# Free-slot semaphores given an initial credit in the second attention layer and the MLP, with their waits renumbered

A Trainium2 kernel in raw Bass, reviewed for correctness before it was run.

## The reference

~~~python
import numpy as np
import jax
import jax.numpy as jnp
def _softmax(x, axis=-1):
    return jax.nn.softmax(x, axis=axis)
def _gelu(x):
    return jax.nn.gelu(x, approximate=True)
def _silu(x):
    return jax.nn.silu(x)
def _sigmoid(x):
    return jax.nn.sigmoid(x)
def _layernorm(x, axis=-1, eps=1e-05):
    m = jnp.mean(x, axis=axis, keepdims=True)
    v = jnp.var(x, axis=axis, keepdims=True)
    return (x - m) / jnp.sqrt(v + eps)
def _scatter_add(tgt, idx, src, axis=0):
    return tgt.at[idx].add(src)
def _segment_sum(src, seg, n):
    return jax.ops.segment_sum(src, seg, n)
kernel_name = 'mk_xattn_seq_d2_seqx_r4_1b2e32'
def setup_inputs(seed: int=0):
    np.random.seed(seed)
    _w = jnp.asarray
    def _rec_inputs():
        import jax
        import jax.numpy as jnp
        _rk = jax.random.key(seed)
        x = -0.0005146 + 1 * jax.random.normal(jax.random.fold_in(_rk, 1), (16, 128, 512), jnp.float32)
        _lenS = 128 - jax.random.randint(jax.random.fold_in(_rk, 7), (16,), 0, max(1, 128 // 4) + 1, jnp.int32)
        _lenS2 = 128 - jax.random.randint(jax.random.fold_in(_rk, 8), (16,), 0, max(1, 128 // 4) + 1, jnp.int32)
        _ctx_2048P = jax.random.normal(jax.random.fold_in(_rk, 11), (16, 16, 512), jnp.float32)
        _ctx_2048c = jax.random.dirichlet(jax.random.fold_in(_rk, 511), 0.3 * jnp.ones((16,), jnp.float32), (16, 128))
        _ctx_2048t = jnp.einsum('bsk,bkd->bsd', _ctx_2048c, _ctx_2048P)
        _ctx_2048t = _ctx_2048t * jax.lax.rsqrt(jnp.mean(jnp.square(_ctx_2048t)) + 1e-12) * 0.953939
        ctx_2048 = -0.000392918 + 0.999932 * (_ctx_2048t + 0.3 * jax.random.normal(jax.random.fold_in(_rk, 611), (16, 128, 512), jnp.float32))
        _validS = jnp.arange(128)[None, :] < _lenS[:, None]
        _validS2 = jnp.arange(128)[None, :] < _lenS2[:, None]
        _causal = jnp.tril(jnp.ones((128, 128), dtype=bool))
        mask_BxS2_ik0 = jnp.where(jnp.broadcast_to(_validS2[:, :], (16, 128)), 0, 1).astype(jnp.int32)
        mask_Bx1xSxS2_ff0 = jnp.where(jnp.ones((16, 1, 128, 128), dtype=bool), 0.0, -1000000000.0).astype(jnp.float32)
        return (x, ctx_2048, mask_BxS2_ik0, mask_Bx1xSxS2_ff0)
    x, ctx_2048, mask_BxS2_ik0, mask_Bx1xSxS2_ff0 = _rec_inputs()
    def _L0_xattn_setup():
        import jax, jax.numpy as jnp
        import numpy as np
        B, P, K, H, NH = (4, 512, 64, 512, 16)
        DH = H // NH
        EPS = 1e-06
        def rmsnorm(x, w):
            var = jnp.mean(jnp.square(x), axis=-1, keepdims=True)
            return x * jax.lax.rsqrt(var + EPS) * w
        key = jax.random.key(seed)
        ks = jax.random.split(key, 12)
        s = 0.02
        return {'x': jax.random.normal(ks[0], (B, P, H), jnp.float32), 'latents': jax.random.normal(ks[1], (B, K, H), jnp.float32), 'attention_mask': jax.random.randint(ks[2], (B, P), 0, 2, jnp.int32), 'q_w': s * jax.random.normal(ks[3], (H, H), jnp.float32), 'q_b': jnp.zeros((H,), jnp.float32), 'kv_w': s * jax.random.normal(ks[4], (H, 2 * H), jnp.float32), 'kv_b': jnp.zeros((2 * H,), jnp.float32), 'out_w': s * jax.random.normal(ks[5], (H, H), jnp.float32), 'out_b': jnp.zeros((H,), jnp.float32), 'postnorm_w': jnp.ones((H,), jnp.float32), 'mlp_w1': s * jax.random.normal(ks[6], (H, 4 * H), jnp.float32), 'mlp_b1': jnp.zeros((4 * H,), jnp.float32), 'mlp_w2': s * jax.random.normal(ks[7], (4 * H, H), jnp.float32), 'mlp_b2': jnp.zeros((H,), jnp.float32)}
    _L0_xattn_all = _L0_xattn_setup()
    _L0_xattn_in = {k: v for k, v in _L0_xattn_all.items() if k in ('q_w', 'q_b', 'kv_w', 'kv_b', 'out_w', 'out_b', 'postnorm_w', 'mlp_w1', 'mlp_b1', 'mlp_w2', 'mlp_b2')}
    del _L0_xattn_all
    def _L1_xattn_setup():
        import jax, jax.numpy as jnp
        import numpy as np
        H = 512
        NH = 32
        KVH = 8
        HD = H // NH
        GROUPS = NH // KVH
        EPS = 1e-06
        B, L, S = (4, 256, 256)
        def _gqa_forward(hidden_state, encoder_hidden_state, encoder_attention_mask, Wq, bq, Wk, bk, Wv, bv, Wo, bo, gamma, beta):
            b, l, _ = hidden_state.shape
            s = encoder_hidden_state.shape[1]
            q = hidden_state @ Wq + bq
            k = encoder_hidden_state @ Wk + bk
            v = encoder_hidden_state @ Wv + bv
            q = q.reshape(b, l, KVH, GROUPS, HD).transpose(0, 2, 3, 1, 4)
            k = k.reshape(b, s, KVH, HD).transpose(0, 2, 1, 3)
            v = v.reshape(b, s, KVH, HD).transpose(0, 2, 1, 3)
            scale = 1.0 / jnp.sqrt(jnp.asarray(HD, q.dtype))
            scores = jnp.einsum('bkgld,bksd->bkgls', q, k) * scale
            scores = scores + encoder_attention_mask[:, :, None, :, :]
            attn = jax.nn.softmax(scores, axis=-1)
            out = jnp.einsum('bkgls,bksd->bkgld', attn, v)
            out = out.transpose(0, 3, 1, 2, 4).reshape(b, l, H)
            out = out @ Wo + bo
            x = out + hidden_state
            mu = jnp.mean(x, axis=-1, keepdims=True)
            var = jnp.var(x, axis=-1, keepdims=True)
            return (x - mu) * jax.lax.rsqrt(var + EPS) * gamma + beta
        key = jax.random.key(seed)
        ks = jax.random.split(key, 12)
        sd = 0.02
        return {'hidden_state': jax.random.normal(ks[0], (B, L, H), jnp.float32), 'encoder_hidden_state': jax.random.normal(ks[1], (B, S, H), jnp.float32), 'encoder_attention_mask': jnp.zeros((B, 1, L, S), jnp.float32), 'Wq': jax.random.normal(ks[2], (H, H), jnp.float32) * sd, 'bq': jnp.zeros((H,), jnp.float32), 'Wk': jax.random.normal(ks[3], (H, KVH * HD), jnp.float32) * sd, 'bk': jnp.zeros((KVH * HD,), jnp.float32), 'Wv': jax.random.normal(ks[4], (H, KVH * HD), jnp.float32) * sd, 'bv': jnp.zeros((KVH * HD,), jnp.float32), 'Wo': jax.random.normal(ks[5], (H, H), jnp.float32) * sd, 'bo': jnp.zeros((H,), jnp.float32), 'gamma': jnp.ones((H,), jnp.float32), 'beta': jnp.zeros((H,), jnp.float32)}
    _L1_xattn_all = _L1_xattn_setup()
    _L1_xattn_in = {k: v for k, v in _L1_xattn_all.items() if k in ('Wq', 'bq', 'Wk', 'bk', 'Wv', 'bv', 'Wo', 'bo', 'gamma', 'beta')}
    del _L1_xattn_all
    return {'x': x, 'ctx_2048': ctx_2048, 'mask_BxS2_ik0': mask_BxS2_ik0, 'mask_Bx1xSxS2_ff0': mask_Bx1xSxS2_ff0, 'L0_xattn_q_w': _L0_xattn_in['q_w'], 'L0_xattn_q_b': _L0_xattn_in['q_b'], 'L0_xattn_kv_w': _L0_xattn_in['kv_w'], 'L0_xattn_kv_b': _L0_xattn_in['kv_b'], 'L0_xattn_out_w': _L0_xattn_in['out_w'], 'L0_xattn_out_b': _L0_xattn_in['out_b'], 'L0_xattn_postnorm_w': _L0_xattn_in['postnorm_w'], 'L0_xattn_mlp_w1': _L0_xattn_in['mlp_w1'], 'L0_xattn_mlp_b1': _L0_xattn_in['mlp_b1'], 'L0_xattn_mlp_w2': _L0_xattn_in['mlp_w2'], 'L0_xattn_mlp_b2': _L0_xattn_in['mlp_b2'], 'L1_xattn_Wq': _L1_xattn_in['Wq'], 'L1_xattn_bq': _L1_xattn_in['bq'], 'L1_xattn_Wk': _L1_xattn_in['Wk'], 'L1_xattn_bk': _L1_xattn_in['bk'], 'L1_xattn_Wv': _L1_xattn_in['Wv'], 'L1_xattn_bv': _L1_xattn_in['bv'], 'L1_xattn_Wo': _L1_xattn_in['Wo'], 'L1_xattn_bo': _L1_xattn_in['bo'], 'L1_xattn_gamma': _L1_xattn_in['gamma'], 'L1_xattn_beta': _L1_xattn_in['beta']}
def reference(x, ctx_2048, mask_BxS2_ik0, mask_Bx1xSxS2_ff0, L0_xattn_q_w, L0_xattn_q_b, L0_xattn_kv_w, L0_xattn_kv_b, L0_xattn_out_w, L0_xattn_out_b, L0_xattn_postnorm_w, L0_xattn_mlp_w1, L0_xattn_mlp_b1, L0_xattn_mlp_w2, L0_xattn_mlp_b2, L1_xattn_Wq, L1_xattn_bq, L1_xattn_Wk, L1_xattn_bk, L1_xattn_Wv, L1_xattn_bv, L1_xattn_Wo, L1_xattn_bo, L1_xattn_gamma, L1_xattn_beta):
    import jax
    import jax.numpy as jnp
    def _L0_xattn_ref(x, latents, attention_mask, q_w, q_b, kv_w, kv_b, out_w, out_b, postnorm_w, mlp_w1, mlp_b1, mlp_w2, mlp_b2):
        import jax, jax.numpy as jnp
        import numpy as np
        B, P, K, H, NH = (4, 512, 64, 512, 16)
        DH = H // NH
        EPS = 1e-06
        def rmsnorm(x, w):
            var = jnp.mean(jnp.square(x), axis=-1, keepdims=True)
            return x * jax.lax.rsqrt(var + EPS) * w
        b, p, _ = x.shape
        k_len = latents.shape[1]
        residual = latents
        h = jnp.concatenate([x, latents], axis=1)
        q = (latents @ q_w + q_b).reshape(b, k_len, NH, DH)
        kv = (h @ kv_w + kv_b).reshape(b, p + k_len, NH, DH, 2)
        kmat, v = (kv[..., 0], kv[..., 1])
        attn = jnp.einsum('bkhd,bnhd->bhkn', q, kmat) / DH
        full_mask = jnp.concatenate([attention_mask.astype(bool), jnp.ones((b, k_len), bool)], axis=-1)
        attn = jnp.where(full_mask[:, None, None, :], attn, -jnp.inf)
        attn = jax.nn.softmax(attn.astype(jnp.float32), axis=-1).astype(q.dtype)
        attn_out = jnp.einsum('bhkn,bnhd->bkhd', attn, v).reshape(b, k_len, H)
        attn_out = attn_out @ out_w + out_b + residual
        out = rmsnorm(attn_out, postnorm_w)
        out = jax.nn.gelu(out @ mlp_w1 + mlp_b1) @ mlp_w2 + mlp_b2
        return out + residual
    def _L1_xattn_ref(hidden_state, encoder_hidden_state, encoder_attention_mask, Wq, bq, Wk, bk, Wv, bv, Wo, bo, gamma, beta):
        import jax, jax.numpy as jnp
        import numpy as np
        H = 512
        NH = 32
        KVH = 8
        HD = H // NH
        GROUPS = NH // KVH
        EPS = 1e-06
        B, L, S = (4, 256, 256)
        def _gqa_forward(hidden_state, encoder_hidden_state, encoder_attention_mask, Wq, bq, Wk, bk, Wv, bv, Wo, bo, gamma, beta):
            b, l, _ = hidden_state.shape
            s = encoder_hidden_state.shape[1]
            q = hidden_state @ Wq + bq
            k = encoder_hidden_state @ Wk + bk
            v = encoder_hidden_state @ Wv + bv
            q = q.reshape(b, l, KVH, GROUPS, HD).transpose(0, 2, 3, 1, 4)
            k = k.reshape(b, s, KVH, HD).transpose(0, 2, 1, 3)
            v = v.reshape(b, s, KVH, HD).transpose(0, 2, 1, 3)
            scale = 1.0 / jnp.sqrt(jnp.asarray(HD, q.dtype))
            scores = jnp.einsum('bkgld,bksd->bkgls', q, k) * scale
            scores = scores + encoder_attention_mask[:, :, None, :, :]
            attn = jax.nn.softmax(scores, axis=-1)
            out = jnp.einsum('bkgls,bksd->bkgld', attn, v)
            out = out.transpose(0, 3, 1, 2, 4).reshape(b, l, H)
            out = out @ Wo + bo
            x = out + hidden_state
            mu = jnp.mean(x, axis=-1, keepdims=True)
            var = jnp.var(x, axis=-1, keepdims=True)
            return (x - mu) * jax.lax.rsqrt(var + EPS) * gamma + beta
        return _gqa_forward(hidden_state, encoder_hidden_state, encoder_attention_mask, Wq, bq, Wk, bk, Wv, bv, Wo, bo, gamma, beta)
    x = _L0_xattn_ref(ctx_2048, x, mask_BxS2_ik0, L0_xattn_q_w, L0_xattn_q_b, L0_xattn_kv_w, L0_xattn_kv_b, L0_xattn_out_w, L0_xattn_out_b, L0_xattn_postnorm_w, L0_xattn_mlp_w1, L0_xattn_mlp_b1, L0_xattn_mlp_w2, L0_xattn_mlp_b2)
    x = _L1_xattn_ref(x, ctx_2048, mask_Bx1xSxS2_ff0, L1_xattn_Wq, L1_xattn_bq, L1_xattn_Wk, L1_xattn_bk, L1_xattn_Wv, L1_xattn_bv, L1_xattn_Wo, L1_xattn_bo, L1_xattn_gamma, L1_xattn_beta)
    return x
_drawn_inputs = setup_inputs
def setup_inputs(seed=0):
    import zlib
    import numpy as np
    out = dict(_drawn_inputs(seed))
    spreads = {'L0_xattn_q_b': (0.0, 0.8),
     'L0_xattn_kv_b': (0.0, 0.774),
     'L0_xattn_out_b': (0.0, 1.228),
     'L0_xattn_postnorm_w': (1.0, 0.2),
     'L0_xattn_mlp_b1': (0.0, 0.1),
     'L0_xattn_mlp_b2': (0.0, 0.1),
     'L1_xattn_bq': (0.0, 0.8),
     'L1_xattn_bk': (0.0, 2.0),
     'L1_xattn_bv': (0.0, 0.1),
     'L1_xattn_bo': (0.0, 0.1),
     'L1_xattn_gamma': (1.0, 0.2),
     'L1_xattn_beta': (0.0, 0.1)}
    factors = {'L0_xattn_q_w': 8.0,
     'L0_xattn_kv_w': 8.0,
     'L0_xattn_out_w': 4.96,
     'L1_xattn_Wq': 7.34,
     'L1_xattn_Wk': 7.172}
    for name, (base, spread) in spreads.items():
        noise = np.random.default_rng([zlib.crc32(name.encode()), seed]).standard_normal(out[name].shape)
        drawn = base * np.exp(spread * noise) if base else spread * noise
        out[name] = jnp.asarray(drawn.astype(out[name].dtype))
    for name, factor in factors.items():
        out[name] = (out[name] * factor).astype(out[name].dtype)
    return out
~~~

## The kernel before

This version passed the check below.

Parts that the change does not touch are left out, as marked.

~~~python
from contextlib import ExitStack
import concourse.bass as bass
from concourse import mybir
F32 = mybir.dt.float32
F32R = mybir.dt.float32r
I32 = mybir.dt.int32
ALU = mybir.AluOpType
ACT = mybir.ActivationFunctionType
AX = mybir.AxisListType
B, R, H = 16, 128, 512
P = 128
KC = H // P
FF = 4 * H
FC = FF // P
EPS = 1e-6
HEADS0, DH0 = 16, 32
HEADS1, KV1, DH1 = 32, 8, 16
GROUPS1 = HEADS1 // KV1
NEWTON = 3
NEG = -1e30
SB = 4
RC = 2
ROUNDS = KC // RC
HALVES = ("hi", "lo")
PASSES = ((0, 0), (0, 1), (1, 0))
class Walk:
    def __init__(self, per_step):
        self.per_step, self.n, self.it, self.steps = per_step, dict.fromkeys(per_step, 0), None, 0
    def enter(self, it, steps):
        self.it, self.steps, self.entered = it, steps, dict(self.n)
    def leave(self, iterations):
# ... lines 32 to 58 left out
def xattn_kernel(nc, x, ctx_rows, key_mask, add_mask, q_w0, q_b0, kv_w0, kv_b0, out_w0, out_b0, post_w0,
                 w1, b1, w2, b2, Wq, bq, Wk, bk, Wv, bv, Wo, bo, gamma, beta, out):
    with ExitStack() as top:
        ident = top.enter_context(nc.sbuf_tensor("ident", [P, P], F32))
        between = top.enter_context(nc.sbuf_tensor("between", [P, KC, B * R], F32))
        S = [top.enter_context(nc.psum_tensor(f"S{j}", [P, 512], F32)) for j in range(SB)]
        J = [top.enter_context(nc.psum_tensor(f"J{j}", [P, 512], F32)) for j in range(2)]
        O = top.enter_context(nc.psum_tensor("O", [P, 512], F32))
        T = top.enter_context(nc.psum_tensor("T", [P, 512], F32))
# ... lines 68 to 73 left out
def attention(nc, top, L, ident, between, banks, x, ctx_rows, mask, q_w, q_b, kv, o_w, o_b,
              norm_w, norm_b, out):
    S, J, O, T = banks
    st = ExitStack()
    def sb(name, shape, dt=F32):
        return st.enter_context(nc.sbuf_tensor(f"{name}_{L}", shape, dt))
    def sem(name):
        return top.enter_context(nc.semaphore(f"{name}_{L}"))
# ... lines 82 to 84 left out
    KW = H if L == 0 else KV1 * DH1
    with st:
# ... lines 87 to 107 left out
        QT = [sb(f"QT{i}", [P, KC, R]) for i in range(2)]
        if L == 0:
            KT = [sb(f"KT{i}", [P, KC, keys]) for i in range(2)]
            V = [sb(f"V{i}", [P, 2, H]) for i in range(2)]
            mrow = [sb(f"mrow{i}", [P, R], I32) for i in range(2)]
            madd = [sb(f"madd{i}", [P, keys]) for i in range(2)]
        else:
            Kn = sb("Kn", [P, KW])
            KT = [sb(f"KT{i}", [P, 2, R]) for i in range(2)]
            V = [sb(f"V{i}", [P, SB, 2, 32]) for i in range(2)]
# ... lines 118 to 144 left out
        (resid_ready, madd_ready, hT_hi, max_ready, p_ready, rec_ready, aT_hi, aT_lo, squared,
         small, nrm_ready, scaled, fin_ready) = map(
            sem, ("resid_ready", "madd_ready", "hT_hi", "max_ready", "p_ready", "rec_ready", "aT_hi",
                  "aT_lo", "squared", "small", "nrm_ready", "scaled", "fin_ready"))
        PER_STEP = dict(J=8 if L == 0 else 3, S=2 * ROUNDS, O=ROUNDS, T=2 + 1 + 1 + ROUNDS,
                        entry=1, hT=2, round=ROUNDS, bank=SB * ROUNDS, aT=ROUNDS, done=1,
                        small=(1 if L == 0 else 4) + 2 + 2 * NEWTON)
        ROW_LOADS = 2 if L == 0 else 3
        CONSTS = 16 * (5 if L == 0 else 6)
        PREPARED = 1 if L == 0 else 2
# ... lines 155 to 194 left out
        def all_steps(eng, w, do):
            project(do, 0, 0)
            step(do, 0, 0, behind=False)
            with eng.Fori(0, (B - 2) // 2) as it:
                w.enter(it, 2)
                step(do, it * 2 + 1, 1)
                step(do, it * 2 + 2, 0)
                w.leave((B - 2) // 2)
            step(do, B - 1, 1, ahead=False)
# ... lines 204 to 225 left out
        with nc.Block() as block:
            @block.sync
            def _(sp):
                def load_rows(b, s):
                    sp.dma_start(rows[s][:, 0, :], ctx_rows[b]).then_inc(rows_loaded[s], 16)
                    if L == 0:
                        sp.dma_start(rows[s][:, 1, :], x[b]).then_inc(rows_loaded[s], 16)
                    else:
                        for a in range(2):
                            sp.dma_start(rows[s][:, 1, a * 256:(a + 1) * 256],
                                         between[:, 2 * s + a, bass.ds((b - s) * R, 256)])\
                                .then_inc(rows_loaded[s], 16)
                def load_mask(b, s):
                    if L == 0:
                        sp.dma_start(mrow[s][:, :], mask[b].partition_broadcast(P)).then_inc(mask_loaded[s], 16)
                    else:
                        sp.dma_start(madd[s][:, :], mask[b, 0]).then_inc(mask_loaded[s], 16)
                def load_next(b, s):
                    entries, halves = b + 1, b * 2 + 2
                    if not isinstance(b, int):
                        entries, halves = sp.snap(entries), sp.snap(halves)
                    sp.wait_ge(resid_ready, entries)
                    sp.wait_ge(hT_hi, halves)
                    load_rows(b + 2, s)
                    if L == 0:
                        sp.wait_ge(madd_ready, b + 1)
                    else:
                        sp.wait_ge(max_ready, (b + 1) * (SB * ROUNDS))
                    load_mask(b + 2, s)
                def store(b, s):
                    if L == 1:
                        sp.wait_ge(fin_ready, b + 1)
                        sp.dma_start(out[b], fin[s][:, :]).then_inc(stored[s], 16)
                load_rows(0, 0)
                for u, (loads, _) in enumerate(units):
                    if u >= 2:
                        sp.wait_ge(w_split, splits_before[u - 1])
                    for to, frm in loads:
                        sp.dma_start(to, frm).then_inc(stage_loaded[u % 2], 16)
                load_mask(0, 0)
                load_rows(1, 1)
                load_mask(1, 1)
                load_next(0, 0)
                with sp.Fori(0, (B - 4) // 2) as it:
                    load_next(it * 2 + 1, 1)
                    store(it * 2, 0)
                    load_next(it * 2 + 2, 0)
                    store(it * 2 + 1, 1)
                load_next(B - 3, 1)
                for b in range(B - 4, B):
                    store(b, b % 2)
                if L == 1:
                    for s in range(2):
                        sp.wait_ge(stored[s], 16 * (B // 2))
            @block.gpsimd
            def _(pool):
                vectors = [(bq_all[:, :], q_b), (bo_all[:, :], o_b), (nw_all[:, :], norm_w)]
                if L == 0:
                    vectors += [(bkv_all[:, :], kv[1])]
                else:
                    vectors += [(bkv_all[:, 0:KW], kv[1]), (bkv_all[:, KW:2 * KW], kv[3]),
                                (nb_all[:, :], norm_b)]
                for to, frm in vectors:
                    pool.dma_start(to, frm.partition_broadcast(P)).then_inc(consts_loaded, 16)
                if L == 0:
                    pool.dma_start(bk_part[:, :, :], kv[1].rearrange("(c p two) -> p c two", p=P, two=2))\
                        .then_inc(consts_loaded, 16)
                    pool.memset(ident[:, :], 0.0).then_inc(zeroed, 1)
                    for s in range(2):
                        pool.memset(madd[s][:, R:2 * R], 0.0).then_inc(zeroed, 1)
                    pool.wait_ge(zeroed, 3)
                    pool.affine_select(out=ident[:, :], in_=ident[:, :], compare_op=ALU.not_equal,
                                       fill=1.0, base=0, pattern=[[-1, P]], channel_multiplier=1)\
                        .then_inc(prepared, 1)
                else:
                    for s in range(2):
                        pool.memset(V[s][:, :, :, :], 0.0).then_inc(prepared, 1)
                pool.wait_ge(consts_loaded, CONSTS)
                def residual(b, s, uses):
                    if not isinstance(b, int):
                        pool.wait_ge(nrm_ready, b - 1)
                    pool.wait_ge(rows_loaded[s], (uses + 1) * (16 * ROW_LOADS))
                    pool.tensor_tensor(resid[s][:, :], rows[s][:, 1, :], bo_all[:, :], ALU.add)\
                        .then_inc(resid_ready, 1)
                def scale_and_shift(b, s, uses):
                    if L == 1:
                        pool.wait_ge(nrm_ready, b + 1)
                        pool.wait_ge(stored[s], uses * 16)
                        pool.tensor_tensor(fin[s][:, :], nrm[:, :], nw_all[:, :], ALU.mult).then_inc(scaled, 1)
                        pool.wait_ge(scaled, b + 1)
                        pool.tensor_tensor(fin[s][:, :], fin[s][:, :], nb_all[:, :], ALU.add)\
                            .then_inc(fin_ready, 1)
                residual(0, 0, 0)
                residual(1, 1, 0)
                with pool.Fori(0, (B - 2) // 2) as it:
                    for s in range(2):
                        residual(it * 2 + s + 2, s, it + 1)
                        scale_and_shift(it * 2 + s, s, it)
                for s in range(2):
                    scale_and_shift(B - 2 + s, s, (B - 2) // 2)
            @block.scalar
            def _(act):
                w = Walk(PER_STEP)
                for u, (_, splits) in enumerate(units):
                    act.wait_ge(stage_loaded[u % 2], 16 * loads_to_slot[u])
                    for frm, (hi, _) in splits:
                        nc.scalar.activation(hi[:, :, :], frm, ACT.Copy).then_inc(w_hi, 1)
                act.wait_ge(consts_loaded, CONSTS)
                act.wait_ge(prepared, PREPARED)
                def turn(b, s):
                    for kind in range(2):
                        _, n = w.use("T")
                        act.wait_ge(T_full, n + 1)
                        nc.scalar.activation(hT[0][:, :, kind, :], T[:, :].rearrange("p (k r) -> p k r", k=KC),
                                             ACT.Copy).then_inc(hT_hi, 1)
                def query(b, s):
                    w.use("J")
                def key(b, s, c):
                    j, n = w.use("J", 2)
                    if L == 0:
                        act.wait_ge(J_full[j], n + 1)
                        nc.scalar.activation(KT[s][:, c, :], J[j][:, 0:keys], ACT.Identity,
                                             bias=bk_part[:, c, 0:1]).then_inc(J_taken[j], 1)
                def value(b, s, kind):
                    w.use("J")
                def turn_query(b, s):
                    _, n = w.use("T")
                    act.wait_ge(T_full, n + 1)
                    nc.scalar.activation(QT[s][:, :, :], T[:, :].rearrange("p (k r) -> p k r", k=KC),
                                         ACT.Copy).then_inc(T_taken, 1)
                def turn_key(b, s):
                    _, n = w.use("T")
                    act.wait_ge(T_full, n + 1)
                    for a in range(2):
                        last = nc.scalar.activation(KT[s][:, a, :], T[:, 0:R], ACT.Copy,
                                                    scale=parity[:, a:a + 1])
                    last.then_inc(T_taken, 1)
                def scores(b, s, r):
                    slot, _ = w.use("round", 2)
                    w.use("S")
                    for j in range(SB):
                        n = w.event("bank")
                        act.wait_ge(max_ready, n)
                        for h in range(per_bank):
                            part = pr[slot][:, j, h * keys:(h + 1) * keys]
# ... lines 371 to 374 left out
                def probs(b, s, r):
                    _, n = w.use("S")
                    for j in range(1, SB, 2):
                        act.wait_ge(S_full[j], n + 1)
                        nc.scalar.activation(pT[:, j, :], S[j][:, :], ACT.Copy).then_inc(S_taken[j], 1)
                def values(b, s, r):
                    _, n = w.use("T")
                    act.wait_ge(T_full, n + 1)
                    nc.scalar.activation(recT[:, :, :], T[:, 0:RC * R].rearrange("p (c r) -> p c r", c=RC),
                                         ACT.Copy).then_inc(T_taken, 1)
                    _, n = w.use("O")
                    act.wait_ge(O_taken, n + 1)
                    nc.scalar.activation(aTs[0][:, RC * r:RC * (r + 1), :], aT[:, :, :], ACT.Copy)\
                        .then_inc(aT_hi, 1)
                def output(b, s):
                    j, n = w.use("J", 2)
                    if L == 0:
                        act.wait_ge(J_taken[j], n + 1)
                        nc.scalar.activation(squares[:, :], res[:, :], ACT.Square, accum_out=stat[:, 0:1])\
                            .then_inc(squared, 1)
                def finish(b, s):
                    if L == 0:
                        _, n = w.use("T")
                        act.wait_ge(T_full, n + 1)
                        nc.scalar.activation(between[:, :, bass.ds(b * R, R)],
                                             T[:, :].rearrange("p (k r) -> p k r", k=KC),
                                             ACT.Copy).then_inc(T_taken, 1)
                all_steps(act, w, dict(turn=turn, query=query, key=key, value=value, turn_query=turn_query,
                                       turn_key=turn_key, scores=scores, probs=probs, values=values,
                                       output=output, finish=finish))
            @block.vector
            def _(dve):
# ... lines 407 to 433 left out
                def query(b, s):
                    j, n = w.use("J", 2)
                    dve.wait_ge(J_full[j], n + 1)
                    if L == 0:
                        nc.vector.tensor_tensor(Qn[:, :], J[j][:, :], bq_all[:, :], ALU.add)\
                            .then_inc(J_taken[j], 1)
                    else:
                        def by_group(t):
                            return t[:, :].rearrange("p (g c d) -> p g c d", c=GROUPS1, d=DH1)
                        nc.vector.tensor_tensor(Qn[:, :].rearrange("p (c g d) -> p g c d", c=GROUPS1, d=DH1),
                                                by_group(J[j]), by_group(bq_all), ALU.add)\
                            .then_inc(J_taken[j], 1)
                def key(b, s, c):
                    j, n = w.use("J", 2)
                    if L == 1:
                        dve.wait_ge(J_full[j], n + 1)
                        nc.vector.tensor_tensor(Kn[:, :], J[j][:, 0:KW], bkv_all[:, 0:KW], ALU.add)
                        for a in range(2):
                            def heads(t):
                                return t[:, KW:2 * KW].rearrange("p (m a d) -> p a m d", a=2, d=DH1)[:, a]
                            last = nc.vector.tensor_tensor(V[s][:, :, a, a * DH1:(a + 1) * DH1],
                                                           heads(J[j]), heads(bkv_all), ALU.add)
                        last.then_inc(J_taken[j], 1)
                def value(b, s, kind):
                    j, n = w.use("J", 2)
                    dve.wait_ge(J_full[j], n + 1)
                    nc.vector.tensor_tensor(V[s][:, kind, :], J[j][:, :],
                                            bkv_all[:, :].rearrange("p (f two) -> p f two", two=2)[:, :, 1],
                                            ALU.add).then_inc(J_taken[j], 1)
                def turn_query(b, s):
                    w.use("T")
                def turn_key(b, s):
                    w.use("T")
                def scores(b, s, r):
                    slot, _ = w.use("round", 2)
                    _, n = w.use("S")
                    if r == 0:
                        if L == 0:
                            dve.wait_ge(madd_ready, b + 1)
                        else:
                            _, m = w.use("entry", 2)
                            dve.wait_ge(mask_loaded[s], (m + 1) * 16)
                    for j in range(SB):
                        w.event("bank")
                        part = pr[slot][:, j, :].rearrange("p (h k) -> p h k", k=keys)
                        dve.wait_ge(S_full[j], n + 1)
# ... lines 480 to 486 left out
                def probs(b, s, r):
                    slot = r % 2
                    _, n = w.use("S")
                    dve.wait_ge(p_ready, w.so_far("bank"))
                    for c in range(RC):
                        if L == 0:
                            heads = den[slot][:, :].rearrange("p (j c) -> p c j", c=RC)[:, c]
                            spread = heads.unsqueeze(2).broadcast_to([P, SB, DH0])
                            to = rec[slot][:, c, :].rearrange("p (j d) -> p j d", j=SB)
                        else:
                            heads = den[slot][:, :].rearrange("p (j c a) -> p c j a", c=RC, a=2)[:, c]
                            spread = heads.unsqueeze(3).broadcast_to([P, SB, 2, DH1])
                            to = rec[slot][:, c, :].rearrange("p (j a d) -> p j a d", j=SB, a=2)
                        last = nc.vector.reciprocal(to, spread)
                    last.then_inc(rec_ready, 1)
                    for j in range(0, SB, 2):
                        dve.wait_ge(S_full[j], n + 1)
                        nc.vector.tensor_copy(pT[:, j, :], S[j][:, :]).then_inc(S_taken[j], 1)
# ... lines 505 to 529 left out
                def output(b, s):
                    j, n = w.use("J", 2)
                    done = w.event("done")
                    dve.wait_ge(resid_ready, b + 1)
                    dve.wait_ge(J_full[j], n + 1)
                    nc.vector.tensor_tensor(res[:, :], J[j][:, :], resid[s][:, :], ALU.add)\
                        .then_inc(J_taken[j], 1)
                    if L == 0:
                        dve.wait_ge(squared, done)
                        nc.vector.tensor_scalar(stat[:, 1:2], stat[:, 0:1], 1.0 / H, EPS, ALU.mult, ALU.add)\
                            .then_inc(small, 1)
# ... lines 541 to 544 left out
                    else:
                        dve.wait_ge(J_taken[j], n + 1)
                        nc.vector.bn_stats(stat[:, 4:10], res[:, :]).then_inc(small, 1)
                        dve.wait_ge(small, w.event("small"))
                        mean_e, var_e, mean_o, var_o, gap, var = (
                            stat[:, c:c + 1] for c in (5, 6, 8, 9, 11, 12))
                        nc.vector.tensor_tensor(stat[:, 0:1], mean_e, mean_o, ALU.add)
                        nc.vector.scalar_tensor_tensor(var, var_e, H * EPS, var_o, ALU.add, ALU.add)
                        nc.vector.tensor_tensor(gap, mean_e, mean_o, ALU.subtract).then_inc(small, 1)
                        dve.wait_ge(small, w.event("small"))
                        nc.vector.tensor_scalar(stat[:, 0:1], stat[:, 0:1], 0.5, None, ALU.mult)
                        nc.vector.scalar_tensor_tensor(stat[:, 13:14], gap, 0.25, gap, ALU.mult, ALU.mult)\
                            .then_inc(small, 1)
                        dve.wait_ge(small, w.event("small"))
                        nc.vector.scalar_tensor_tensor(stat[:, 1:2], var, 1.0 / H, stat[:, 13:14], ALU.mult,
                                                       ALU.add).then_inc(small, 1)
                        dve.wait_ge(small, w.event("small"))
                        inverse_root()
                        dve.wait_ge(scaled, done - 1)
                        nc.vector.tensor_scalar(nrm[:, :], res[:, :], stat[:, 0:1], stat[:, 2:3],
                                                ALU.subtract, ALU.mult).then_inc(nrm_ready, 1)
                def finish(b, s):
                    if L == 0:
                        w.use("T")
                all_steps(dve, w, dict(turn=turn, query=query, key=key, value=value, turn_query=turn_query,
                                       turn_key=turn_key, scores=scores, probs=probs, values=values,
                                       output=output, finish=finish))
            @block.tensor
            def _(pe):
                w = Walk(PER_STEP)
                pe.wait_ge(prepared, PREPARED)
                if L == 1:
                    pe.wait_ge(zeroed, 1)
                pe.wait_ge(w_split, splits_before[-1])
                def turn(b, s):
                    _, e = w.use("entry", 2)
                    pe.wait_ge(rows_loaded[s], (e + 1) * (16 * ROW_LOADS))
# ... lines 582 to 588 left out
                def query(b, s):
                    pe.wait_ge(T_taken, w.so_far("T"))
                    j, n = w.use("J", 2)
                    pe.wait_ge(J_taken[j], n)
                    split_product(nc, J[j][:, :], lambda h, k: hT[h][:, k, 1, :], lambda h, k: wq[h][:, k, :], KC)\
                        .then_inc(J_full[j], 1)
                def key(b, s, c):
                    j, n = w.use("J", 2)
                    pe.wait_ge(J_taken[j], n)
                    if L == 0:
                        mm = split_product(nc, J[j][:, 0:keys], lambda h, k: wk[h][:, k, c * P:(c + 1) * P],
# ... lines 600 to 604 left out
                def value(b, s, kind):
                    j, n = w.use("J", 2)
                    pe.wait_ge(J_taken[j], n)
                    split_product(nc, J[j][:, :], lambda h, k: hT[h][:, k, kind, :],
                                  lambda h, k: wv[h][:, k, :], KC).then_inc(J_full[j], 1)
                def turn_query(b, s):
                    for i in range(2):
                        pe.wait_ge(J_taken[i], w.so_far("J", 2, i))
                    _, n = w.use("T")
                    pe.wait_ge(T_taken, n)
# ... lines 615 to 621 left out
                def scores(b, s, r):
                    if r == 0:
                        for i in range(2):
                            pe.wait_ge(J_taken[i], w.so_far("J", 2, i))
                        pe.wait_ge(T_taken, w.so_far("T"))
                    _, n = w.use("S")
                    for c in range(RC):
                        for j in range(SB):
                            if c == 0:
                                pe.wait_ge(S_taken[j], n)
# ... lines 632 to 637 left out
                def probs(b, s, r):
                    slot = r % 2
                    _, n = w.use("S")
                    for j in range(SB):
                        pe.wait_ge(p_ready, w.event("bank"))
                        pe.wait_ge(S_taken[j], n)
                        for q in range(4):
# ... lines 645 to 648 left out
                def values(b, s, r):
# ... lines 650 to 657 left out
                    pe.wait_ge(O_taken, n)
                    for j in range(SB):
                        pe.wait_ge(S_taken[j], w.so_far("S"))
                    if L == 0:
                        for c in range(RC):
                            for kind in range(2):
                                for j in range(SB):
                                    head = 4 * (RC * r + c) + j
                                    at = (c * 2 + kind) * R
# ... lines 667 to 669 left out
                    else:
                        for a in range(2):
                            for j in range(SB):
                                mm = nc.tensor.matmul(O[32 * j:32 * (j + 1), 0:RC * R], V[s][:, j, a, :],
                                                      pT[:, j, a * RC * R:(a + 1) * RC * R],
                                                      start=a == 0, stop=a == 1)
                    mm.then_inc(O_full, 1)
                def output(b, s):
                    pe.wait_ge(aT_lo, (w.event("done")) * ROUNDS)
                    j, n = w.use("J", 2)
                    pe.wait_ge(J_taken[j], n)
                    split_product(nc, J[j][:, :], lambda h, k: aTs[h][:, k, :], lambda h, k: wo[h][:, k, :], KC)\
                        .then_inc(J_full[j], 1)
                def finish(b, s):
                    if L == 0:
                        _, n = w.use("T")
                        pe.wait_ge(T_taken, n)
                        pe.wait_ge(nrm_ready, w.so_far("done"))
                        for k in range(KC):
                            mm = nc.tensor.transpose(T[:, k * R:(k + 1) * R], nrm[:, k * P:(k + 1) * P], ident[:, :])
# ... lines 690 to 693 left out
def mlp(nc, top, between, S, J, x, w1, b1, w2, b2):
    PAIRS, PR = B // 2, 2 * R
    LAG = 2
    RING = 4
    UNIT = 1024
    st = ExitStack()
    def sb(name, shape, dt=F32):
        return st.enter_context(nc.sbuf_tensor(f"{name}_m", shape, dt))
    def sem(name):
        return top.enter_context(nc.semaphore(f"{name}_m"))
    with st:
# ... lines 705 to 715 left out
        J_full = [sem(f"J_full{i}") for i in range(2)]
        J_taken = [sem(f"J_taken{i}") for i in range(2)]
        A_full = [sem(f"A_full{i}") for i in range(4)]
        A_taken = [sem(f"A_taken{i}") for i in range(4)]
        resid_loaded = [sem(f"resid_loaded{t}") for t in range(2)]
        resid_ready = [sem(f"resid_ready{t}") for t in range(2)]
        n_hi, n_split, g_hi, g_split = map(sem, ("n_hi", "n_split", "g_hi", "g_split"))
        PER_PAIR = dict(J=FC, g=FC, pair=1, n=1)
# ... lines 724 to 734 left out
        def all_pairs(eng, w, prepare, pair):
            prepare(0, 0)
            with eng.Fori(0, (PAIRS - 2) // 2) as it:
                w.enter(it, 2)
                for t in range(2):
                    pair(it * 2 + t, t, True)
                w.leave((PAIRS - 2) // 2)
            pair(PAIRS - 2, 0, True)
            pair(PAIRS - 1, 1, False)
        with nc.Block() as block:
            @block.sync
            def _(sp):
                for u, (_, frm, _) in enumerate(units):
                    if u >= 2:
                        sp.wait_ge(w_split, u - 1)
                    sp.dma_start(staged(u), frm).then_inc(stage_loaded[u % 2], 16)
                with sp.Fori(0, PAIRS // 2) as it:
                    for t in range(2):
                        for r in range(2):
                            sp.wait_ge(A_taken[2 * (1 - t) + r], it + t)
                            sp.dma_start(resid[r][:, :], x[it * 4 + 2 * t + r]).then_inc(resid_loaded[r], 16)
            @block.gpsimd
            def _(pool):
                pool.dma_start(b2_all[:, :], b2.partition_broadcast(P)).then_inc(consts_loaded, 16)
                with nc.allow_non_contiguous_dma(reason="2048 bias values, one per partition and chunk"):
                    pool.dma_start(b1_part[:, :, :], b1.rearrange("(c p a) -> p c a", p=P, a=1))\
                        .then_inc(consts_loaded, 16)
                pool.wait_ge(consts_loaded, 32)
                with pool.Fori(0, PAIRS) as i:
                    for t in range(2):
                        pool.wait_ge(resid_loaded[t], i * 16 + 16)
                        pool.tensor_tensor(resid[t][:, :], resid[t][:, :], b2_all[:, :], ALU.add)\
                            .then_inc(resid_ready[t], 1)
            @block.scalar
            def _(act):
                w = Walk(PER_PAIR)
                for u, (_, _, (hi, _)) in enumerate(units):
                    act.wait_ge(stage_loaded[u % 2], 16 * (u // 2 + 1))
                    nc.scalar.activation(hi, staged(u), ACT.Copy).then_inc(w_hi, 1)
                act.wait_ge(consts_loaded, 32)
                def prepare(i, t):
                    nc.scalar.activation(nT[t][0][:, :, :], between[:, :, bass.ds(i * PR, PR)], ACT.Copy)\
                        .then_inc(n_hi, 1)
                def pair(i, t, ahead):
                    for f in range(FC):
                        j, n = w.use("J", 2)
                        slot = f % RING
                        act.wait_ge(J_full[j], n + 1)
                        nc.scalar.activation(g[slot][:, :], J[j][:, 0:PR], ACT.Gelu_apprx_tanh,
                                             bias=b1_part[:, f, :]).then_inc(J_taken[j], 1)
                        act.wait_ge(J_taken[j], n + 1)
                        nc.scalar.activation(gs[slot][0][:, :], g[slot][:, :], ACT.Copy).then_inc(g_hi, 1)
                        if ahead and f == FC // 2:
                            prepare(i + 1, 1 - t)
                all_pairs(act, w, prepare, pair)
            @block.vector
            def _(dve):
                w = Walk(PER_PAIR)
                for u, (_, _, (hi, lo)) in enumerate(units):
                    dve.wait_ge(w_hi, u + 1)
                    nc.vector.tensor_tensor(lo, staged(u), hi.bitcast(F32), ALU.subtract).then_inc(w_split, 1)
                def prepare(i, t):
                    dve.wait_ge(n_hi, w.event("n"))
                    nc.vector.tensor_tensor(nT[t][1][:, :, :], between[:, :, bass.ds(i * PR, PR)],
                                            nT[t][0][:, :, :].bitcast(F32), ALU.subtract).then_inc(n_split, 1)
                def pair(i, t, ahead):
                    for f in range(FC):
                        slot = f % RING
                        dve.wait_ge(g_hi, w.event("g"))
                        nc.vector.tensor_tensor(gs[slot][1][:, :], g[slot][:, :], gs[slot][0][:, :].bitcast(F32),
                                                ALU.subtract).then_inc(g_split, 1)
                        if ahead and f == FC // 2:
                            prepare(i + 1, 1 - t)
                    _, n = w.use("pair", 2)
                    for r in range(2):
                        bank = 2 * t + r
                        dve.wait_ge(resid_ready[r], i + 1)
                        dve.wait_ge(A_full[bank], n + 1)
                        nc.vector.tensor_tensor(between[:, 2 * r:2 * r + 2, bass.ds(i * PR, PR)],
                                                S[bank][:, :].rearrange("p (a c) -> p a c", a=2),
                                                resid[r][:, :].rearrange("p (a c) -> p a c", a=2), ALU.add)\
                            .then_inc(A_taken[bank], 1)
                all_pairs(dve, w, prepare, pair)
            @block.tensor
            def _(pe):
                w = Walk(PER_PAIR)
                pe.wait_ge(w_split, len(units))
                def prepare(i, t):
                    pass
                def pair(i, t, ahead):
                    _, m = w.use("pair", 2)
                    pe.wait_ge(n_split, i + 1)
                    def up_product(f):
                        j, n = w.use("J", 2)
                        pe.wait_ge(J_taken[j], n)
                        split_product(nc, J[j][:, 0:PR], lambda h, k: up[h][:, k, f * P:(f + 1) * P],
                                      lambda h, k: nT[t][h][:, k, :], KC).then_inc(J_full[j], 1)
                    for f in range(LAG):
                        up_product(f)
                    for f in range(FC):
                        if f + LAG < FC:
                            up_product(f + LAG)
                        pe.wait_ge(g_split, w.event("g"))
                        for r in range(2):
                            bank = 2 * t + r
                            if f == 0:
                                pe.wait_ge(A_taken[bank], m)
                            mm = split_product(nc, S[bank][:, :],
                                               lambda h, k: gs[f % RING][h][:, r * R:(r + 1) * R],
                                               lambda h, k: down[h][:, f, :], 1, f == 0, f == FC - 1)
                            if f == FC - 1:
                                mm.then_inc(A_full[bank], 1)
                all_pairs(pe, w, prepare, pair)
_INS = ["x", "ctx_2048", "mask_BxS2_ik0", "mask_Bx1xSxS2_ff0", "L0_xattn_q_w", "L0_xattn_q_b",
        "L0_xattn_kv_w", "L0_xattn_kv_b", "L0_xattn_out_w", "L0_xattn_out_b", "L0_xattn_postnorm_w",
        "L0_xattn_mlp_w1", "L0_xattn_mlp_b1", "L0_xattn_mlp_w2", "L0_xattn_mlp_b2",
        "L1_xattn_Wq", "L1_xattn_bq", "L1_xattn_Wk", "L1_xattn_bk", "L1_xattn_Wv", "L1_xattn_bv",
        "L1_xattn_Wo", "L1_xattn_bo", "L1_xattn_gamma", "L1_xattn_beta"]
_OUTS = [((B, R, H), "float32")]
def kernel(**inputs):
    import numpy as _np
    import concourse.bacc as _bacc
    from concourse import mybir as _mybir
    from concourse.bass_utils import run_bass_kernel_spmd as _run
    nc = _bacc.Bacc("TRN2", target_bir_lowering=False, num_devices=1)
    arrays, args = {}, []
    for name in _INS:
        a = _np.ascontiguousarray(inputs[name])
        arrays[f"in_{name}"] = a
        args.append(nc.dram_tensor(f"in_{name}", a.shape, _mybir.dt.from_np(a.dtype), kind="ExternalInput").ap())
    for i, (shape, dtype) in enumerate(_OUTS):
        dt = _mybir.dt.from_np(_np.dtype(dtype))
        args.append(nc.dram_tensor(f"out_{i}", shape, dt, kind="ExternalOutput").ap())
# ... lines 868 to 871 left out
~~~

## The change

Several semaphores signal that a buffer is free again, and the first wait on each was trivially true at zero. The change starts these semaphores with one credit, given by a `nop` on the engine that later returns the credits: `stored` and `scaled` in the second attention layer, `J_taken` and `A_taken` in the MLP. Every wait on them is raised by one unit, 16 for the store semaphore. The order of the work is meant to stay as it was, with no wait on them left at zero.

~~~diff
--- before.py
+++ after.py
@@ -255,8 +255,11 @@
                 def store(b, s):
                     if L == 1:
                         sp.wait_ge(fin_ready, b + 1)
                         sp.dma_start(out[b], fin[s][:, :]).then_inc(stored[s], 16)
+                if L == 1:
+                    for s in range(2):
+                        sp.nop().then_inc(stored[s], 16)
                 load_rows(0, 0)
                 for u, (loads, _) in enumerate(units):
                     if u >= 2:
                         sp.wait_ge(w_split, splits_before[u - 1])
@@ -275,9 +278,9 @@
                 for b in range(B - 4, B):
                     store(b, b % 2)
                 if L == 1:
                     for s in range(2):
-                        sp.wait_ge(stored[s], 16 * (B // 2))
+                        sp.wait_ge(stored[s], 16 * (B // 2 + 1))
             @block.gpsimd
             def _(pool):
                 vectors = [(bq_all[:, :], q_b), (bo_all[:, :], o_b), (nw_all[:, :], norm_w)]
                 if L == 0:
@@ -309,13 +312,15 @@
                         .then_inc(resid_ready, 1)
                 def scale_and_shift(b, s, uses):
                     if L == 1:
                         pool.wait_ge(nrm_ready, b + 1)
-                        pool.wait_ge(stored[s], uses * 16)
+                        pool.wait_ge(stored[s], uses * 16 + 16)
                         pool.tensor_tensor(fin[s][:, :], nrm[:, :], nw_all[:, :], ALU.mult).then_inc(scaled, 1)
-                        pool.wait_ge(scaled, b + 1)
+                        pool.wait_ge(scaled, b + 2)
                         pool.tensor_tensor(fin[s][:, :], fin[s][:, :], nb_all[:, :], ALU.add)\
                             .then_inc(fin_ready, 1)
+                if L == 1:
+                    pool.nop().then_inc(scaled, 1)
                 residual(0, 0, 0)
                 residual(1, 1, 0)
                 with pool.Fori(0, (B - 2) // 2) as it:
                     for s in range(2):
@@ -559,9 +564,9 @@
                         nc.vector.scalar_tensor_tensor(stat[:, 1:2], var, 1.0 / H, stat[:, 13:14], ALU.mult,
                                                        ALU.add).then_inc(small, 1)
                         dve.wait_ge(small, w.event("small"))
                         inverse_root()
-                        dve.wait_ge(scaled, done - 1)
+                        dve.wait_ge(scaled, done)
                         nc.vector.tensor_scalar(nrm[:, :], res[:, :], stat[:, 0:1], stat[:, 2:3],
                                                 ALU.subtract, ALU.mult).then_inc(nrm_ready, 1)
                 def finish(b, s):
                     if L == 0:
@@ -750,9 +755,9 @@
                     sp.dma_start(staged(u), frm).then_inc(stage_loaded[u % 2], 16)
                 with sp.Fori(0, PAIRS // 2) as it:
                     for t in range(2):
                         for r in range(2):
-                            sp.wait_ge(A_taken[2 * (1 - t) + r], it + t)
+                            sp.wait_ge(A_taken[2 * (1 - t) + r], it + t + 1)
                             sp.dma_start(resid[r][:, :], x[it * 4 + 2 * t + r]).then_inc(resid_loaded[r], 16)
             @block.gpsimd
             def _(pool):
                 pool.dma_start(b2_all[:, :], b2.partition_broadcast(P)).then_inc(consts_loaded, 16)
@@ -767,8 +772,10 @@
                             .then_inc(resid_ready[t], 1)
             @block.scalar
             def _(act):
                 w = Walk(PER_PAIR)
+                for j in range(2):
+                    act.nop().then_inc(J_taken[j], 1)
                 for u, (_, _, (hi, _)) in enumerate(units):
                     act.wait_ge(stage_loaded[u % 2], 16 * (u // 2 + 1))
                     nc.scalar.activation(hi, staged(u), ACT.Copy).then_inc(w_hi, 1)
                 act.wait_ge(consts_loaded, 32)
@@ -781,16 +788,18 @@
                         slot = f % RING
                         act.wait_ge(J_full[j], n + 1)
                         nc.scalar.activation(g[slot][:, :], J[j][:, 0:PR], ACT.Gelu_apprx_tanh,
                                              bias=b1_part[:, f, :]).then_inc(J_taken[j], 1)
-                        act.wait_ge(J_taken[j], n + 1)
+                        act.wait_ge(J_taken[j], n + 2)
                         nc.scalar.activation(gs[slot][0][:, :], g[slot][:, :], ACT.Copy).then_inc(g_hi, 1)
                         if ahead and f == FC // 2:
                             prepare(i + 1, 1 - t)
                 all_pairs(act, w, prepare, pair)
             @block.vector
             def _(dve):
                 w = Walk(PER_PAIR)
+                for bank in range(SB):
+                    dve.nop().then_inc(A_taken[bank], 1)
                 for u, (_, _, (hi, lo)) in enumerate(units):
                     dve.wait_ge(w_hi, u + 1)
                     nc.vector.tensor_tensor(lo, staged(u), hi.bitcast(F32), ALU.subtract).then_inc(w_split, 1)
                 def prepare(i, t):
@@ -825,9 +834,9 @@
                     _, m = w.use("pair", 2)
                     pe.wait_ge(n_split, i + 1)
                     def up_product(f):
                         j, n = w.use("J", 2)
-                        pe.wait_ge(J_taken[j], n)
+                        pe.wait_ge(J_taken[j], n + 1)
                         split_product(nc, J[j][:, 0:PR], lambda h, k: up[h][:, k, f * P:(f + 1) * P],
                                       lambda h, k: nT[t][h][:, k, :], KC).then_inc(J_full[j], 1)
                     for f in range(LAG):
                         up_product(f)
@@ -837,9 +846,9 @@
                         pe.wait_ge(g_split, w.event("g"))
                         for r in range(2):
                             bank = 2 * t + r
                             if f == 0:
-                                pe.wait_ge(A_taken[bank], m)
+                                pe.wait_ge(A_taken[bank], m + 1)
                             mm = split_product(nc, S[bank][:, :],
                                                lambda h, k: gs[f % RING][h][:, r * R:(r + 1) * R],
                                                lambda h, k: down[h][:, f, :], 1, f == 0, f == FC - 1)
                             if f == FC - 1:
~~~

## The check

The check is the build for the chip, then a run in the instruction-level simulator with its race detector on. The run must end, and the outputs must be finite and agree with the reference within bounds. The ways it can end:

A. it passes
B. a data race: two accesses to the same memory (SBUF, PSUM or DRAM) that nothing orders, a PSUM bank conflict among them
C. a semaphore race: a wait that different increments can meet, or an increment or clear that is not ordered with a wait and can change what the wait sees
D. deadlock or hang: instructions wait on each other for ever, whether the build finds the cycle, the simulator stops, or the run times out
E. NaN or inf turns up in an output or on the way
F. wrong values: finite, but they differ from the reference by more than the check allows
G. a read of memory that was never written or still holds another tile's data, or an access out of bounds
H. the build refuses the kernel: no space, an operand or instruction that the hardware rules do not allow, or a check of the builder such as low-precision accumulation
I. the chip stops the program with an error

## The review, before the run

The change touches only semaphore arithmetic. The question is whether every wait moved with its prime, and whether a prime can be mistaken for a real completion.

**`stored[s]` (L1).** SP adds 16 per slot by `nop` as its first act, before `load_rows(0, 0)`.
- Pool waits `uses * 16 + 16`. At `uses = 0` that is 16, the prime alone. At `uses = 1` it is 32, the prime plus the first store from that slot. At the tail `uses = 7` gives 128, the prime plus stores 0, 2, …, 12 (or 1, 3, …, 13).
- The closing wait is `16 * (B // 2 + 1)` = 144, the prime plus 8 stores.
- The first store cannot add to the count before Pool's first wait. It sits behind `sp.wait_ge(fin_ready, b + 1)`, and Pool raises `fin_ready` only after passing that wait. Later stores in a slot are chained the same way, so two DMAs of one slot are never both in flight.

**`scaled` (L1).** Pool primes 1 after `consts_loaded`.
- DVE waits `done`, which is b + 1 in step b. The L0 line `dve.wait_ge(squared, done)` confirms this numbering. It therefore needs the prime plus b multiplies, the same as the old `done - 1`.
- Pool's own wait `b + 2` is the prime plus b + 1 multiplies, so the in-place add still follows its multiply.
- The prime depends on nothing that DVE produces, so there is no cycle. L0 never uses `scaled`, and the `nop` is guarded.

**`J_taken[j]` (MLP).** ACT primes both slots before the weight split.
- PE waits `n + 1`: 1 for the first use, then one more per Gelu read.
- ACT's wait after the Gelu is `n + 2`: prime, n earlier reads, and this one. Leaving it at `n + 1` would have let the Copy read `g[slot]` too early, but it was raised.
- The first Gelu increment comes after `J_full`, which PE raises after consuming the prime, so the two increments are ordered.

**`A_taken[bank]` (MLP).** DVE primes all four banks.
- PE waits `m + 1` at `f == 0`.
- SP waits `it + t + 1`. For t = 0 it reads banks 2 and 3, which hold the prime plus `it` odd pairs, so the value is `it + 1`. For t = 1 it reads banks 0 and 1, which hold the prime plus `it + 1` even pairs, so the value is `it + 2`. Both match.
- `resid[r]` is still not refilled until DVE has added it.
- The pair-1 increment needs `resid_ready`, and so SP's own second load. It cannot run ahead of SP's first wait on banks 2 and 3.

**Unconverted waits.** No other visible wait names these four semaphores. The attention layers have their own `J_taken`, created under another name.

**Meaning of a `nop` increment.** The Trainium skill's PSUM page warns that an increment on a `nop` is not a completion signal for earlier engine work. Here no earlier work in the block is being reported: the buffers are simply free, and real releases remain attached to the reading instruction.

**Registers in loops.** ACT now needs `n + 1` and `n + 2`. Since `n + 2` at f equals `n + 1` at f + 2, this adds about one distinct value per slot. DVE already waits on 32 distinct `g` values per trip.

**Data, shapes and numerics.** No operand, access pattern, dtype or PSUM flag changed.

**Least trusted place.** `sp.nop().then_inc(stored[s], 16)` deserves the least trust. The Trainium skill's DMA page advises dedicating a semaphore to DMA, with a value of zero at its first DMA use; here a sequencer instruction adds 16 first. By count and order this is sound: the prime is fully visible before any store is issued, and every threshold remains a multiple of 16. The remaining risk is a builder check on the size or mixing of increments, or a detector that dislikes two kinds of producer. No line shown enforces either.

Chances: A 69%, B 3%, C 10%, D 4%, E 1%, F 2%, G 1%, H 9%, I 1%.

Forecast: A.

## The result

The version passed the check.

## Which parts matter

Each of these was run through the same check:

- the change without its part at lines 279 to 318 (from `sp.wait_ge(stored[s], 16 * (B // 2))`) of the kernel before: deadlocked ("DeadlockException: Deadlock detected! / simulate(): machine quiescent with 15 timeline(s) still parked — deadlock: /   core 0 I-4729: parked on SemWait { wait: SyncWait { sync_type: semaphore, id: 194, ant_name: Some("T_full_1"), wait_mode: sem_ge_reg, wait_value: None, wait_reg: Some("Activation_tmp_4726") }, receive_overhead_ns: 8 }")
- the change without its part at lines 563 to 754 (from `dve.wait_ge(scaled, done - 1)`) of the kernel before: failed with a data race ("RaceCondition: Single-core race (core 0) / WRITE(resid0_m) without proper synchronization with prior op WRITE(resid0_m) that updates resid_loaded0_m to 16, but this WRITE only waited on resid_loaded0_m >= 0. Both are SDMA packets (numbered per (queue, engine) ring, over the whole run, in the order their producers registered them): prior is packets on HWDGE queue of SP (qSPDynamicHW) engines 0,1,2,3,4,5,6,7,8,9,10,11,12,13,14,15 (#68 on engine 0); current is packets on HWDGE queue of SP (qSPDynamicHW) engines 0,1,2,3,4,5,6,7,8,9,10,11,12,13,14,15 (#70 on ")
- the change without its part at lines 829 to 841 (from `pe.wait_ge(J_taken[j], n)`) of the kernel before: failed with a data race ("PsumBankConflict: PSUM bank conflict (core 0): Activation READ(J0) and the earlier PE WRITE(J0) both use PSUM bank 4, partitions 0-31, and nothing orders them: the earlier instruction is PE instruction #3166 and engine Activation is only synchronized with PE instructions through #3148. Two engines may not access one 2048-byte PSUM bank within the same 32-partition quadrant at the same time, reads included and whether or not their bytes overlap (here partitions 0-127 on PE and 0-127 on Activation): the bank is one single-ported RAM per partition and the h")

## Why

The change holds because every visible wait on a primed semaphore rose by exactly the prime. Each prime also stands before the first work that could use it. The passing run covers the whole set. Three runs with a part left out show that primes and raised waits must go together.

**`scaled` in the second layer.** Pool primes it with `pool.nop().then_inc(scaled, 1)` before its loop. DVE then waits `dve.wait_ge(scaled, done)` before it writes `nrm`. In step 0 that is 1, the prime alone. In step b it is the prime plus b multiplies.

The run without the part at lines 279 to 318 kept DVE's raised wait but lost the prime. Pool's code order is `residual(0, 0, 0)`, `residual(1, 1, 0)`, then trip 0 of its loop. That trip begins with `residual` for row 2, which waits `pool.wait_ge(nrm_ready, b - 1)`, so 1. The multiply that raises `scaled` comes after it. DVE in step 0 waits for `scaled` at 1, and its `nrm_ready` increment comes after that wait. Each holds what the other needs, and the run deadlocked. The tool names ACT parked on `T_full_1`; by the code that is read here as a later victim, since no ACT wait shown is on either semaphore.

**`A_taken` and the residual loads in the MLP.** SP waits `it + t + 1`. In trip 0 with t = 0 it reads banks 2 and 3 and needs only the prime. With t = 1 it reads banks 0 and 1 and needs 2: the prime plus the first pair's add. That add waits on `resid_ready[r]`, which Pool raises after `resid_loaded`, so the second load into `resid[r]` follows the first load and its use.

With the part at lines 563 to 754 left out, the t = 1 wait was 1 and the prime alone met it. The detector reported two SDMA writes to `resid0_m`, the later having waited only on "resid_loaded0_m >= 0".

**`J_taken` in the MLP.** PE waits `n + 1`. The third product, f = 2, is the second use of `J[0]`, and PE issues it before any `g_split` wait. It needs 2: the prime plus the Gelu's read for f = 0.

With the part at lines 829 to 841 left out the wait was 1, met by the prime. The tool reported a conflict between ACT's read of `J0` and a PE write of `J0`, which fits.

**`stored` in the second layer.** Pool waits `uses * 16 + 16`. The first use needs the prime alone, and the second the prime plus one store. SP issues a store only after `fin_ready`, which Pool raises after that wait, so no store can stand in for the prime. The last wait is 144, the prime plus eight stores.

**What the runs leave open.** Each reverted part held several edits, and only the first failure was printed:
- The loosened `scaled` wait in the second run and the loosened `pe.wait_ge(A_taken[bank], m + 1)` in the third were not reported separately.
- In the first run the `stored` waits were also one unit loose, but the deadlock came instead.
- ACT's `n + 2` left at `n + 1` was not run; by the code, the Copy could then read `g[slot]` before its Gelu had finished.
- Removing the primes on `stored`, `J_taken` or `A_taken` was not run.

## On a chip

The Trainium skill's DMA page (DMA: Bandwidth & Descriptors) says a semaphore used by DMA must be 0 at its first DMA use, while `stored[s]` already holds 16 from a `nop` when the first store is issued. The simulator accepted this and the counts are sound by the code, but they break that rule as written, and nothing shown says what a chip does then.

## The review in hindsight

The forecast was right. What decided it was evaluating each wait on real trips and asking whether a prime "can be mistaken for a real completion": `scaled` as "the prime plus b multiplies", SP's wait as `it + 1` and `it + 2`, and PE's as 1 for the first use "then one more per Gelu read". The runs with a part left out broke at these places.

The review named the `stored` prime as least trusted, for its mix of a sequencer increment and DMA increments. The build and the simulator accepted it.

The review closed the cycle question on `scaled` with "The prime depends on nothing that DVE produces", which is right, though it did not mention that Pool also waits on `nrm_ready` inside `residual`, ahead of its first multiply. The position of the `nop`, before the loop that contains that wait, is part of why the statement is true.

## What to carry to other kernels

When a free-slot semaphore is given an initial credit, list every wait on it on every engine and raise them all by the same amount. A wait left unraised is met by one release too few, which here showed as two unordered DMA writes to `resid0_m` and a bank conflict on `J0`; a raised wait without its prime ended in deadlock. Check also that the prime stands in code order before any wait that depends on the engine it is meant to release, and that no earlier work still uses the buffer, since an increment on a `nop` does not by itself report completion of earlier engine work. For a semaphore that DMAs raise, the rule under On a chip speaks against such a credit.
